# Feature rows split into three accumulated matmuls on a 42-wide one-hot, with the per-step order of PE, ACT and DVE rearranged

A Trainium2 kernel in raw Bass, reviewed for correctness before it was run.

## The reference

~~~python
import numpy as np
import jax
import jax.numpy as jnp
def _softmax(x, axis=-1):
    return jax.nn.softmax(x, axis=axis)
def _gelu(x):
    return jax.nn.gelu(x, approximate=True)
def _silu(x):
    return jax.nn.silu(x)
def _sigmoid(x):
    return jax.nn.sigmoid(x)
def _layernorm(x, axis=-1, eps=1e-05):
    m = jnp.mean(x, axis=axis, keepdims=True)
    v = jnp.var(x, axis=axis, keepdims=True)
    return (x - m) / jnp.sqrt(v + eps)
def _scatter_add(tgt, idx, src, axis=0):
    return tgt.at[idx].add(src)
def _segment_sum(src, seg, n):
    return jax.ops.segment_sum(src, seg, n)
kernel_name = 'mk_gnn_resnorm_d1_gnn_r32_1c1727'
def setup_inputs(seed: int=0):
    np.random.seed(seed)
    _w = jnp.asarray
    def _rec_inputs():
        import jax
        import jax.numpy as jnp
        _gk = jax.random.key(seed)
        x = -0.001812 + 1 * jax.random.normal(jax.random.fold_in(_gk, 1), (3125, 32), jnp.float32)
        _s = jax.random.randint(jax.random.fold_in(_gk, 2), (25000,), 0, 3125, jnp.int32)
        _d = jax.random.randint(jax.random.fold_in(_gk, 3), (25000,), 0, 3125, jnp.int32)
        _loop = jnp.arange(3125, dtype=jnp.int32)
        src = jnp.concatenate([_s, _d, _loop])
        dst = jnp.concatenate([_d, _s, _loop])
        _o = jnp.argsort(dst, stable=True)
        src = src[_o]
        dst = dst[_o]
        edge_attr_10 = jax.random.uniform(jax.random.fold_in(_gk, 12), (53125, 10), jnp.float32, 0.0, 0.999998)
        edge_attr_3 = 0.00158508 + 0.999651 * jax.random.normal(jax.random.fold_in(_gk, 13), (53125, 3), jnp.float32)
        edge_weight = jax.random.uniform(jax.random.fold_in(_gk, 14), (53125,), jnp.float32, 0.0, 0.999997)
        return (x, src, dst, edge_attr_10, edge_attr_3, edge_weight)
    x, src, dst, edge_attr_10, edge_attr_3, edge_weight = _rec_inputs()
    def _L0_gnn_setup():
        import jax, jax.numpy as jnp
        import numpy as np
        SQRT3 = 3.0 ** 0.5
        def _mlp(emb, w1, w2):
            h = jax.nn.relu(emb @ w1 / jnp.sqrt(jnp.float32(w1.shape[0])))
            return h @ w2 / jnp.sqrt(jnp.float32(w2.shape[0]))
        key = jax.random.key(seed)
        ks = jax.random.split(key, 10)
        N, E = (10000, 5000)
        x = jax.random.normal(ks[0], (N, 32), jnp.float32)
        edge_src = jax.random.randint(ks[1], (E,), 0, N)
        edge_dst = jax.random.randint(ks[2], (E,), 0, N)
        edge_vec = jax.random.normal(ks[3], (E, 3), jnp.float32)
        emb = jax.random.uniform(ks[4], (E, 10), jnp.float32)
        norm = jax.random.uniform(ks[5], (E,), jnp.float32)
        fc1_w1 = jax.random.normal(ks[6], (10, 16), jnp.float32)
        fc1_w2 = jax.random.normal(ks[7], (16, 512), jnp.float32)
        fc2_w1 = jax.random.normal(ks[8], (10, 16), jnp.float32)
        fc2_w2 = jax.random.normal(ks[9], (16, 384), jnp.float32)
        return dict(x=x, edge_src=edge_src, edge_dst=edge_dst, edge_vec=edge_vec, emb=emb, norm=norm, num_nodes=N, fc1_w1=fc1_w1, fc1_w2=fc1_w2, fc2_w1=fc2_w1, fc2_w2=fc2_w2)
    _L0_gnn_all = _L0_gnn_setup()
    _L0_gnn_in = {k: v for k, v in _L0_gnn_all.items() if k in ('fc1_w1', 'fc1_w2', 'fc2_w1', 'fc2_w2')}
    del _L0_gnn_all
    return {'x': x, 'src': src, 'dst': dst, 'edge_attr_10': edge_attr_10, 'edge_attr_3': edge_attr_3, 'edge_weight': edge_weight, 'L0_gnn_fc1_w1': _L0_gnn_in['fc1_w1'], 'L0_gnn_fc1_w2': _L0_gnn_in['fc1_w2'], 'L0_gnn_fc2_w1': _L0_gnn_in['fc2_w1'], 'L0_gnn_fc2_w2': _L0_gnn_in['fc2_w2']}
def reference(x, src, dst, edge_attr_10, edge_attr_3, edge_weight, L0_gnn_fc1_w1, L0_gnn_fc1_w2, L0_gnn_fc2_w1, L0_gnn_fc2_w2):
    import jax
    import jax.numpy as jnp
    def _L0_gnn_ref(x, edge_src, edge_dst, edge_vec, emb, norm, num_nodes, fc1_w1, fc1_w2, fc2_w1, fc2_w2):
        import jax, jax.numpy as jnp
        import numpy as np
        SQRT3 = 3.0 ** 0.5
        def _mlp(emb, w1, w2):
            h = jax.nn.relu(emb @ w1 / jnp.sqrt(jnp.float32(w1.shape[0])))
            return h @ w2 / jnp.sqrt(jnp.float32(w2.shape[0]))
        E = edge_vec.shape[0]
        r = edge_vec / jnp.linalg.norm(edge_vec, axis=1, keepdims=True)
        sh1 = SQRT3 * r
        xs, xd = (x[edge_src], x[edge_dst])
        s1 = jnp.concatenate([xs[:, :8], xd[:, :8]], axis=1)
        v1 = jnp.concatenate([xs[:, 8:].reshape(E, 8, 3), xd[:, 8:].reshape(E, 8, 3)], axis=1)
        w = _mlp(emb, fc1_w1, fc1_w2)
        Wss = w[:, 0:128].reshape(E, 16, 8)
        Wvv = w[:, 128:256].reshape(E, 16, 8)
        Wsv = w[:, 256:384].reshape(E, 16, 8)
        Wvs = w[:, 384:512].reshape(E, 16, 8)
        a1 = 1.0 / jnp.sqrt(32.0)
        vdot1 = jnp.einsum('euk,ek->eu', v1, sh1) / SQRT3
        s_t = a1 * (jnp.einsum('eu,euw->ew', s1, Wss) + jnp.einsum('eu,euw->ew', vdot1, Wvv))
        v_t = a1 * (jnp.einsum('eu,euw->ew', s1, Wsv)[:, :, None] * sh1[:, None, :] + jnp.einsum('euk,euw->ewk', v1, Wvs))
        w2 = _mlp(emb, fc2_w1, fc2_w2)
        Ass = w2[:, 0:64].reshape(E, 8, 8)
        Avv = w2[:, 64:128].reshape(E, 8, 8)
        Bss = w2[:, 128:192].reshape(E, 8, 8)
        Bvv = w2[:, 192:256].reshape(E, 8, 8)
        Csv = w2[:, 256:320].reshape(E, 8, 8)
        Cvs = w2[:, 320:384].reshape(E, 8, 8)
        a2 = 1.0 / jnp.sqrt(16.0)
        vdot2 = jnp.einsum('euk,ek->eu', v_t, sh1) / SQRT3
        scal = a2 * (jnp.einsum('eu,euw->ew', s_t, Ass) + jnp.einsum('eu,euw->ew', vdot2, Avv))
        gates = a2 * (jnp.einsum('eu,euw->ew', s_t, Bss) + jnp.einsum('eu,euw->ew', vdot2, Bvv))
        vecs = a2 * (jnp.einsum('eu,euw->ew', s_t, Csv)[:, :, None] * sh1[:, None, :] + jnp.einsum('euk,euw->ewk', v_t, Cvs))
        edge_out = jnp.concatenate([jnp.tanh(scal), (vecs * jnp.tanh(gates)[:, :, None]).reshape(E, 24)], axis=1)
        edge_out = edge_out * norm[:, None]
        return jax.ops.segment_sum(edge_out, edge_dst, num_segments=num_nodes)
    x = _layernorm(x + _L0_gnn_ref(x, src, dst, edge_attr_3, edge_attr_10, edge_weight, 3125, L0_gnn_fc1_w1, L0_gnn_fc1_w2, L0_gnn_fc2_w1, L0_gnn_fc2_w2), axis=-1)
    return x
_drawn_inputs = setup_inputs
def setup_inputs(seed=0):
    import zlib
    import numpy as np
    out = dict(_drawn_inputs(seed))
    spreads = {}
    factors = {}
    for name, (base, spread) in spreads.items():
        noise = np.random.default_rng([zlib.crc32(name.encode()), seed]).standard_normal(out[name].shape)
        drawn = base * np.exp(spread * noise) if base else spread * noise
        out[name] = jnp.asarray(drawn.astype(out[name].dtype))
    for name, factor in factors.items():
        out[name] = (out[name] * factor).astype(out[name].dtype)
    return out
~~~

## The kernel before

This version passed the check below.

Parts that the change does not touch are left out, as marked.

~~~python
import math
from contextlib import ExitStack
import concourse.bass as bass
from concourse import mybir
F32 = mybir.dt.float32
BF16 = mybir.dt.bfloat16
I32 = mybir.dt.int32
ALU = mybir.AluOpType
ACT = mybir.ActivationFunctionType
AX = mybir.AxisListType
N = 3125
E = 53125
D = 32
TE = 128
T = 4
BE = TE * T
NB = -(-E // BE)
EP = NB * BE
TILES = NB * T
WIN = 42
PARTS = 3
WK = PARTS * WIN
OH = 10
P = 125
NT = N // P
OC = 40
HID = 10
SB = 12
SUPERS = -(-NB // SB)
CHUNK = 32 * NT
CA = 16
TA = CA * T
HALVES = ((0, 13), (13, NT))
SQRT3 = math.sqrt(3.0)
EPS = 1e-5
def program(nc, xp, xt, src_t, dst_t, base_t, bases_row, emb, vec_t, wgt, w1, w2a, w2b, out):
    ctx = ExitStack()
    with ctx:
        def sb(name, shape, dt=F32):
            return ctx.enter_context(nc.sbuf_tensor(name, shape, dt))
        def sem(name):
            return ctx.enter_context(nc.semaphore(name))
        ident = sb("ident", [128, 128])
        ident_h = sb("ident_h", [128, 128], BF16)
        ones = sb("ones", [128, 1])
        warm = sb("warm", [128, 1])
        warmed = sb("warmed", [128, 1])
        iota_i = sb("iota_i", [128, P], I32)
        iota = sb("iota", [128, P])
        rank_i = sb("rank_i", [128, PARTS, WIN], I32)
        rank = sb("rank", [128, WK], BF16)
        strip_sum = sb("strip_sum", [128, D])
        sel_w = sb("sel_w", [128, 8])
        sel_g = sb("sel_g", [128, 4, 8])
        of_group = sb("of_group", [128, 4])
        of_part = sb("of_part", [128, 4])
        sum_m = sb("sum_m", [128, 4, 8])
        rep_m = sb("rep_m", [128, 4, 16, 8], BF16)
        less = [sb(f"less{n}", [128, 128], BF16) for n in range(2)]
        w_first = sb("w_first", [96, 2, 128], BF16)
        w_f = sb("w_f", [128, 128])
        w_z = sb("w_z", [128, 2, D])
        no_rows = sb("no_rows", [WIN, PARTS, D], BF16)
        src_i = sb("src_i", [128, TILES], I32)
        dst_i = sb("dst_i", [128, TILES], I32)
        dst_f = sb("dst_f", [128, TILES])
        base_i = sb("base_i", [128, NB], I32)
        base_f = sb("base_f", [128, NB])
        bases = sb("bases", [1, NB], I32)
        place = sb("place", [128, TILES], BF16)
        wgt_s = sb("wgt_s", [128, TILES])
        r4 = sb("r4", [128, TILES, 4])
        ext = sb("ext", [128, 1])
        misfits = sb("misfits", [1, 1], I32)
        e_dram = nc.dram_tensor("e_dram", (PARTS, NB * HID, BE), BF16, kind="Internal").ap()
        x_dram = nc.dram_tensor("x_dram", (PARTS, N + WIN, D), BF16, kind="Internal").ap()
        xs_r = [sb(f"xs{n}", [128, T, D]) for n in range(4)]
        window_r = [sb(f"window{n}", [WK, D], BF16) for n in range(3)]
        oh_r = [sb(f"oh{n}", [128, T, WK], BF16) for n in range(OH)]
        oht_r = [sb(f"oht{n}", [WK, BE], BF16) for n in range(2)]
        emb_r = [sb(f"emb{n}", [96, BE], BF16) for n in range(3)]
        e_in = sb("e_in", [SB * HID, BE])
        e_rest = sb("e_rest", [SB * HID, BE])
        e_part = sb("e_part", [SB * HID, PARTS, BE], BF16)
        fe_r = [sb(f"fe{n}", [128, T, 4, 32]) for n in range(2)]
        along = sb("along", [128, T, 3, 16])
        pair = sb("pair", [128, T, 16])
        f_r = [sb(f"f{n}", [128, BE]) for n in range(2)]
        h1_r = [sb(f"h1_{n}", [128, BE]) for n in range(2)]
        h2_r = [sb(f"h2_{n}", [128, BE]) for n in range(3)]
        p_s = sb("p_s", [128, 4, BE])
# ... lines 92 to 103 left out
        at = [20 * T * OC]
        def early(rows, size):
            first = at[0]
            at[0] += size
            assert at[0] <= NB * T * OC
            return late[0:rows, first:first + size]
        xt_s = early(P, NT * D).rearrange("p (m c) -> p m c", m=NT)
        x_rest = early(P, NT * D).rearrange("p (m c) -> p m c", m=NT)
        x_part = early(P, PARTS * NT * D // 2).bitcast(BF16).rearrange("p (n m c) -> p n m c", n=PARTS, m=NT)
        vt = early(128, 3 * TILES).rearrange("p (e k) -> p e k", k=3)
        n2_t = early(128, TILES)
        nrm_t = early(128, TILES)
        inv_t = early(128, TILES)
        tmp_t = early(128, TILES)
        place_f = early(128, TILES)
        bad = early(128, TILES)
        w1_s = early(96, 2 * 128).rearrange("p (n c) -> p n c", n=2)
        w1_mid = early(96, 128).bitcast(BF16).rearrange("p (n c) -> p n c", n=2)
        w2a_s = early(128, 2 * 128).rearrange("p (n c) -> p n c", n=2)
        xd = sb("xd", [128, T, D])
# ... lines 124 to 129 left out
        sq = sb("sq", [128, NT, D])
        st = sb("st", [128, 6, NT])
        ps = ctx.enter_context(nc.psum_tensor("ps", [128, 8, 512], F32))
        f_ps = ps[:, 4, :]
        s2_ps = ps[:, 5, :]
        h1_ps = ps[:, 5, :]
        rows_ps = ps[:, 4, 0:T * D].rearrange("p (t d) -> p t d", t=T)
        h2_ps = ps[:, 6, :]
        v_ps = ps[:, 7, :]
        node_ps = ps[:, 6, 0:WIN]
        oht_ps = ps[0:WK, 6, :].bitcast(BF16)[:, 0:BE]
        e_ps = ps[:, 7, :].rearrange("p (t g c) -> p t g c", t=T, g=4)
        src_loaded = sem("src_loaded")
        xt_loaded = sem("xt_loaded")
        vect_loaded = sem("vect_loaded")
        dst_loaded = sem("dst_loaded")
        bases_loaded = sem("bases_loaded")
# ... lines 147 to 228 left out
        STEPS = range(-5, NB + 6)
        @block.sync
        def _(sp):
            def load_window(m):
                if m >= 3:
                    sp.wait_ge(rows_done, m - 2)
                base = sp.value_load(bases[0:1, m:m + 1], min_val=0, max_val=N - 1)
                sp.dma_start(window_r[m % 3][:], x_dram[:, bass.ds(base, WIN), :]).then_inc(window_loaded[m % 3], 16)
            def load_emb(m):
                sp.wait_ge(e_stored, 16 * (m // SB + 1))
                if m >= 3:
                    sp.wait_ge(h2_done, m - 2)
                for first in (0, 32, 64):
                    sp.dma_start(emb_r[m % 3][first:first + PARTS * HID], e_dram[:, m * HID:m * HID + HID, :]
                                 ).then_inc(emb_loaded[m % 3], 16)
            def load_super(q):
                rows = min(SB, NB - SB * q) * HID
                if q >= 1:
                    sp.wait_ge(e_part_ready, PARTS * q)
                sp.dma_start(e_in[0:rows], emb[SB * HID * q:SB * HID * q + rows, :]).then_inc(e_loaded, 16)
            def store_super(q):
                rows = min(SB, NB - SB * q) * HID
                sp.wait_ge(e_part_ready, PARTS * (q + 1))
                sp.dma_start(e_dram[:, SB * HID * q:SB * HID * q + rows, :].rearrange("n r e -> r n e"), e_part[0:rows]
                             ).then_inc(e_stored, 16)
            sp.dma_start(src_i[:, 0:TA], src_t[:, 0:TA]).then_inc(src_loaded, 16)
            sp.dma_start(xt_s, xp.rearrange("(p m) c -> p m c", p=P)).then_inc(xt_loaded, 16)
            load_super(0)
            sp.dma_start(bases[:], bases_row).then_inc(bases_loaded, 16)
            sp.dma_start(w1_s, w1).then_inc(weights_loaded, 16)
            sp.dma_start(w2a_s, w2a).then_inc(weights_loaded, 16)
            sp.dma_start(w_z[:].rearrange("p n c -> p (n c)"), w2b).then_inc(weights_loaded, 16)
            sp.wait_ge(zeroed, 1)
            sp.dma_start(x_dram[:, N:N + WIN, :].rearrange("n m c -> m n c"), no_rows[:]).then_inc(x_stored, 16)
            for n in range(PARTS):
                sp.wait_ge(x_part_ready, n + 1)
                sp.dma_start(x_dram[n, 0:N, :].rearrange("(p m) c -> p m c", p=P), x_part[:, n, :, :]).then_inc(x_stored, 16)
            sp.wait_ge(bases_loaded, 16)
            sp.wait_ge(x_stored, 64)
            load_window(0)
            load_window(1)
            sp.wait_ge(emb_zeroed, 3)
            load_emb(0)
            load_window(2)
            load_emb(1)
# ... lines 274 to 294 left out
        def _(pool):
# ... lines 296 to 316 left out
            def rest_of_emb(q, n):
                rows = min(SB, NB - SB * q) * HID
                pool.wait_ge(e_part_ready, PARTS * q + n + 1)
                if n == 0:
                    nc.gpsimd.tensor_tensor(e_rest[0:rows], e_in[0:rows], e_part[0:rows, 0, :], ALU.subtract
# ... lines 322 to 330 left out
            def directions(m):
# ... lines 332 to 338 left out
                if m == CA:
                    pool.wait_ge(r4_ready, 2)
                nc.gpsimd.tensor_tensor(along[:], fe[:, :, 1:4, 0:16], r, ALU.mult).then_inc(fe_step, 1)
                nc.gpsimd.tensor_tensor(fe[:, :, 1:4, 16:32], fe[:, :, 0:1, 0:16].to_broadcast([128, T, 3, 16]), r,
                                        ALU.mult).then_inc(directed, 1)
                pool.wait_ge(fe_step, 2 * m + 1)
                nc.gpsimd.tensor_tensor(pair[:], along[:, :, 0, :], along[:, :, 1, :], ALU.add).then_inc(fe_step, 1)
                pool.wait_ge(fe_step, 2 * m + 2)
                nc.gpsimd.tensor_tensor(fe[:, :, 0, 16:32], pair[:], along[:, :, 2, :], ALU.add).then_inc(along_done, 1)
            nc.gpsimd.memset(no_rows[:], 0.0).then_inc(zeroed, 1)
            nc.gpsimd.memset(ones[:], 1.0).then_inc(pool_consts, 1)
            nc.gpsimd.memset(ident[:], 0.0).then_inc(pool_consts, 1)
            nc.gpsimd.iota(iota_i[:], pattern=[[1, P]], base=0, channel_multiplier=0).then_inc(pool_consts, 1)
            nc.gpsimd.iota(rank_i[:], pattern=[[0, PARTS], [1, WIN]], base=0, channel_multiplier=0).then_inc(pool_consts, 1)
            pool.wait_ge(pool_consts, 4)
            nc.gpsimd.affine_select(out=ident[:], in_=ident[:], compare_op=ALU.not_equal, fill=1.0, base=0,
                                    pattern=[[-1, 128]], channel_multiplier=1).then_inc(pool_consts, 1)
            for n in range(3):
                nc.gpsimd.memset(emb_r[n][:], 0.0).then_inc(emb_zeroed, 1)
            pool.wait_ge(src_loaded, 16)
            gather(0, 0, T)
# ... lines 360 to 400 left out
        def _(act):
            def tanhs(k):
                act.wait_ge(gsc_done, k + 1)
                nc.scalar.activation(eo_all[:, k, :, 0:16], gsc[:], ACT.Tanh).then_inc(tanh_done, 1)
            def copy_oht(m):
                act.wait_ge(oht_turned, m + 1)
                if m >= 2:
                    act.wait_ge(rows_done, m - 1)
                nc.scalar.copy(oht_r[m % 2][:], oht_ps).then_inc(oht_copied, 1)
            def copy_f(m):
                act.wait_ge(f_turned, m + 1)
                if m >= 2:
                    act.wait_ge(g_done, m - 1)
                nc.scalar.copy(f_r[m % 2][:], f_ps).then_inc(f_copied, 1)
            def copy_u(k):
                act.wait_ge(s2_done, k + 1)
                if k >= 2:
                    act.wait_ge(tr_done, k - 1)
                nc.scalar.copy(u_r[k % 2][:], s2_ps).then_inc(u_ready, 1)
            def copy_sources(m):
                act.wait_ge(gathered[m % 4], 16 * T * (m // 4 + 1))
                if m >= 2:
# ... lines 423 to 425 left out
            def copy_rows(m):
                act.wait_ge(rows_done, m + 1)
                if m >= 2:
                    act.wait_ge(f_turned, m - 1)
                nc.scalar.copy(fe_r[m % 2][:, :, :, 8:16], rows_ps.rearrange("p t (g u) -> p t g u", u=8)
                               ).then_inc(rows_copied, 1)
            def copy_one_hot(k):
                act.wait_ge(oh_made, k + 1)
                if k >= 2:
                    act.wait_ge(node_done, k - 1)
                nc.scalar.copy(ohs_r[k % 2][:], oh_r[k % OH][:, :, 0:WIN]).then_inc(ohs_ready, 1)
            def part_of_v(m, n):
                act.wait_ge(s1_step, 3 * m + n + 1)
                nc.scalar.copy(v_s[:], v_ps).then_inc(v_step, 1)
            def hidden_1(m):
                act.wait_ge(h1_done, m + 1)
                if m >= 2:
                    act.wait_ge(p_done, m - 1)
                nc.scalar.activation(h1_r[m % 2][:], h1_ps, ACT.Relu, scale=1.0 / math.sqrt(10.0)).then_inc(h1_ready, 1)
            def hidden_2(m):
                act.wait_ge(h2_done, m + 1)
                if m >= 3:
                    act.wait_ge(z_done, m - 2)
                nc.scalar.activation(h2_r[m % 3][:], h2_ps, ACT.Relu, scale=1.0 / math.sqrt(10.0)).then_inc(h2_ready, 1)
            def part_of_emb(q, n):
# ... lines 451 to 455 left out
                else:
                    act.wait_ge(e_rest_ready, q + 1)
                nc.scalar.copy(e_part[0:rows, n, :], (e_in if n == 0 else e_rest)[0:rows]).then_inc(e_part_ready, 1)
            def later_emb(i):
                if i >= 3 and i % SB == 3 and i // SB + 1 < SUPERS:
# ... lines 461 to 469 left out
            nc.scalar.activation(nrm_t[:, 0:TA], n2_t[:, 0:TA], ACT.Sqrt).then_inc(norm_ready, 1)
            for n in range(PARTS):
                if n == 0:
                    act.wait_ge(xt_loaded, 16)
                else:
                    act.wait_ge(x_rest_ready, n)
                nc.scalar.copy(x_part[:, n, :, :], xt_s if n == 0 else x_rest).then_inc(x_part_ready, 1)
                if n == 0:
                    part_of_emb(0, 0)
            part_of_emb(0, 1)
            act.wait_ge(e_part_ready, PARTS)
            act.dma_start(e_dram[:, 0:SB * HID, :].rearrange("n r e -> r n e"), e_part[0:SB * HID]).then_inc(e_stored, 16)
            for i in STEPS:
                if real(i + 4):
                    copy_oht(i + 4)
                if real(i - 4):
                    copy_one_hot(i - 4)
                if real(i + 3) and i >= 2:
                    copy_sources(i + 3)
                if real(i - 4):
                    tanhs(i - 4)
                if real(i):
                    part_of_v(i, 0)
                if real(i + 1):
                    hidden_1(i + 1)
                if real(i):
                    part_of_v(i, 1)
                if real(i + 1):
                    hidden_2(i + 1)
                if real(i + 3) and i < 2:
                    copy_sources(i + 3)
                if real(i + 3):
                    copy_rows(i + 3)
                if real(i):
                    part_of_v(i, 2)
                if real(i - 1):
                    copy_u(i - 1)
                if real(i + 2):
                    copy_f(i + 2)
                later_emb(i)
                if i == 2:
                    act.wait_ge(n2_ready, 2)
                    nc.scalar.activation(nrm_t[:, TA:TILES], n2_t[:, TA:TILES], ACT.Sqrt).then_inc(norm_ready, 1)
            nc.scalar.activation(warmed[:], warm[:], ACT.Sqrt)
            for n, (first, end) in enumerate(HALVES):
                act.wait_ge(nodes_turned, n + 1)
# ... lines 516 to 522 left out
        def _(dve):
            setup = [0]
            def link(ins):
                setup[0] += 1
                ins.then_inc(setup_step, 1)
                dve.wait_ge(setup_step, setup[0])
            def one_hot(m):
                nc.vector.tensor_tensor(oh_r[m % OH][:], rank[:].unsqueeze(1).to_broadcast([128, T, WK]),
                                        place[:, T * m:T * m + T].unsqueeze(2).to_broadcast([128, T, WK]),
                                        ALU.is_equal).then_inc(oh_made, 1)
            def rest_of_x(n):
                dve.wait_ge(x_part_ready, n + 1)
                nc.vector.tensor_tensor(x_rest, xt_s if n == 0 else x_rest, x_part[:, n, :, :], ALU.subtract).then_inc(x_rest_ready, 1)
            def directions(step, first, end):
                part = slice(first, end)
                if step == 0:
                    dve.wait_ge(vect_loaded, 16 if first == 0 else 32)
                    return nc.vector.tensor_tensor(r4[:, part, 1:4], vt[:, part], vt[:, part], ALU.mult)
                if step == 1:
                    return nc.vector.tensor_reduce(n2_t[:, part], r4[:, part, 1:4], AX.X, ALU.add)
                if step == 2:
                    dve.wait_ge(norm_ready, 1 if first == 0 else 2)
                    return nc.vector.reciprocal(inv_t[:, part], nrm_t[:, part])
                if step == 3:
# ... lines 547 to 553 left out
                return nc.vector.tensor_tensor(r4[:, part, 1:4], vt[:, part],
                                               inv_t[:, part].unsqueeze(2).to_broadcast([128, end - first, 3]), ALU.mult)
            nc.vector.memset(warm[:], 1.0).then_inc(warm_set, 1)
            nc.vector.memset(r4[:, :, 0:1], 1.0).then_inc(setup_step, 1)
            setup[0] += 1
            dve.wait_ge(pool_consts, 5)
            link(nc.vector.tensor_copy(ident_h[:], ident[:]))
            link(nc.vector.tensor_copy(rank[:], rank_i[:].rearrange("p n m -> p (n m)")))
            nc.vector.memset(acc[:], 0.0).then_inc(acc_zeroed, 1)
            link(directions(0, 0, TA))
            directions(1, 0, TA).then_inc(n2_ready, 1)
            for step in range(2, 7):
                link(directions(step, 0, TA))
            directions(7, 0, TA).then_inc(r4_ready, 1)
            rest_of_x(0)
            dve.wait_ge(dst_loaded, 32)
            link(nc.vector.tensor_copy(dst_f[:], dst_i[:]))
            link(nc.vector.tensor_copy(base_f[:], base_i[:]))
            dve.wait_ge(x_rest_ready, 1)
            rest_of_x(1)
            link(nc.vector.tensor_tensor(place_f.rearrange("p (b t) -> p b t", t=T), dst_f[:].rearrange("p (b t) -> p b t", t=T),
                                         base_f[:].unsqueeze(2).to_broadcast([128, NB, T]), ALU.subtract))
            nc.vector.tensor_copy(place[:], place_f).then_inc(place_ready, 1)
            dve.wait_ge(place_ready, 1)
            one_hot(0)
# ... lines 579 to 582 left out
            dve.wait_ge(misfit_sum, 1)
            nc.vector.tensor_copy(misfits[:], ps[0:1, 7, 0:1]).then_inc(misfits_ready, 1)
            nc.vector.tensor_copy(iota[:], iota_i[:]).then_inc(consts_ready, 1)
            link(nc.vector.tensor_reduce(strip_sum[:], ident[:].rearrange("p (g c) -> p c g", g=4), AX.X, ALU.add))
            nc.vector.tensor_scalar(centre[:], strip_sum[:], -1.0 / D, None, ALU.add).then_inc(consts_ready, 1)
            link(nc.vector.tensor_reduce(sel_w[:], ident[:].rearrange("p (j c) -> p c j", j=16), AX.X, ALU.add))
            link(nc.vector.memset(sum_m[:, 3:4, :], 0.0))
            nc.vector.tensor_copy(sum_m[:, 0:3, :], sel_w[:].unsqueeze(1).to_broadcast([128, 3, 8])).then_inc(consts_ready, 1)
            c1, c2 = 0.25 / math.sqrt(32.0), 1.0 / 16.0
            dve.wait_ge(weights_loaded, 48)
# ... lines 593 to 595 left out
            nc.vector.tensor_copy(w_first[32:64], w1_mid[32:64]).then_inc(weights_ready, 1)
            nc.vector.tensor_tensor(w_first[64:96], w1_s[64:96], w1_mid[64:96], ALU.subtract).then_inc(weights_ready, 1)
            link(nc.vector.tensor_scalar(w_f[:], w2a_s[:, 1, :], c1 * SQRT3, None, ALU.mult))
            nc.vector.scalar_tensor_tensor(out=w_f[:], in0=w2a_s[:, 0, :], scalar=c1, in1=w_f[:], op0=ALU.mult,
# ... lines 600 to 609 left out
            for g in range(4):
                link(nc.vector.tensor_scalar(sel_g[:, g, :], sel_w[:], of_group[:, g:g + 1], of_part[:, 0:1], ALU.mult, ALU.mult))
                nc.vector.tensor_copy(rep_m[:, g], sel_g[:, g, :].unsqueeze(1).to_broadcast([128, 16, 8])).then_inc(rep_step, 1)
            def products(m):
                dve.wait_ge(g_done, m + 1)
                dve.wait_ge(h1_ready, m + 1)
                nc.vector.tensor_tensor(p_s[:], ps[:, 0:4, :], h1_r[m % 2][:].unsqueeze(1).to_broadcast([128, 4, BE]),
                                        ALU.mult).then_inc(p_done, 1)
            def base_of(k):
                if k == 0:
                    dve.wait_ge(bases_loaded, 16)
                return dve.value_load(bases[0:1, k:k + 1], min_val=0, max_val=N - 1)
            def accumulate(k, base):
                dve.wait_ge(node_done, k + 1)
                if k == 0:
                    dve.wait_ge(acc_zeroed, 1)
                nodes = acc[:, bass.ds(base, WIN)]
                nc.vector.tensor_tensor(nodes, nodes, node_ps, ALU.add).then_inc(acc_done, 1)
            def gated(k):
                gates = eo_all[:, k, :, 0:16]
# ... lines 630 to 661 left out
                nc.vector.tensor_tensor(gsc[:], m2[:, :, 0, :], m2[:, :, 1, :], ALU.add).then_inc(gsc_done, 1)
            for i in STEPS:
                if i == NB + 4:
                    flag = dve.value_load(misfits[0:1, 0:1], min_val=0, max_val=EP)
                if real(i):
                    products(i)
                if real(i - 5):
                    accumulate(i - 5, base_of(i - 5))
                if real(i - 3):
                    gates(i - 3)
                if real(i - 1):
                    products2(i - 1)
                if real(i - 4):
                    gated(i - 4)
                if real(i - 3):
                    gate_sums(i - 3)
                if real(i - 4):
                    outputs(i - 4)
                if real(i + 5) and i + 5 >= 2:
                    one_hot(i + 5)
                for step, at_step in enumerate((0, 1, 3, 4, 5, 6, 7, 8)):
                    if i == at_step:
                        if step >= 1 and step != 2:
                            dve.wait_ge(r4_step, step if step < 2 else step - 1)
                        ins = directions(step, TA, TILES)
                        if step == 1:
# ... lines 688 to 692 left out
            with dve.If(flag):
                dve.wait_ge(acc_done, NB)
                nc.vector.memset(acc[:], 0.0).then_inc(fb_step, 1)
                dve.wait_ge(fb_step, 1)
                with dve.Fori(0, NB) as i:
                    nc.vector.tensor_copy(dst_w[:], dst_f[:, bass.ds(i * T, T)]).then_inc(fb_step, 1)
                    nc.vector.tensor_copy(eo_s, eo_all[:, bass.ds(i, 1), :, 8:OC].rearrange("p b t d -> p (b t) d")
                                          ).then_inc(fb_step, 1)
                    dve.wait_ge(fb_step, i * (2 + 2 * NT) + 3)
                    dve.sem_inc(fb_turn, 1)
                    with dve.Fori(0, NT) as m:
                        nc.vector.tensor_tensor(oh_w, iota[:].unsqueeze(1).to_broadcast([128, T, P]),
                                                dst_w[:].unsqueeze(2).to_broadcast([128, T, P]), ALU.is_equal).then_inc(fb_oh, 1)
                        dve.wait_ge(fb_oh, i * NT + m + 1)
                        nc.vector.tensor_scalar(dst_w[:], dst_w[:], -float(P), None, ALU.add).then_inc(fb_step, 1)
                        dve.wait_ge(fb_mm, i * NT + m + 1)
                        nodes = acc[0:D, bass.ds(m * P, P)]
                        nc.vector.tensor_tensor(nodes, nodes, ps[0:D, 0, 0:P], ALU.add).then_inc(fb_step, 1)
                        dve.wait_ge(fb_step, i * (2 + 2 * NT) + m * 2 + 5)
                nc.vector.engine_nop().then_inc(sums_ready, 1)
            with dve.Else():
                dve.wait_ge(acc_done, NB)
                nc.vector.engine_nop().then_inc(sums_ready, 1)
            turned = [0]
# ... lines 717 to 745 left out
        def _(pe):
            def turn_one_hot(m):
                pe.wait_ge(oh_made, m + 1)
                if m >= 1:
                    pe.wait_ge(oht_copied, m)
                if m >= 4:
                    pe.wait_ge(h2_ready, m - 3)
                if m >= 9:
                    pe.wait_ge(acc_done, m - 8)
                for t in range(T):
                    last = nc.tensor.transpose(oht_ps[:, TE * t:TE * t + TE], oh_r[m % OH][:, t, :], ident_h[:])
                last.then_inc(oht_turned, 1)
            def turn_features(m):
                pe.wait_ge(along_done, m + 1)
                pe.wait_ge(rows_copied, min(m + 2, NB))
                for t in range(T):
                    last = nc.tensor.transpose(f_ps[:, TE * t:TE * t + TE],
                                               fe_r[m % 2][:, t].rearrange("p g c -> p (g c)"), ident[:])
                last.then_inc(f_turned, 1)
            def sum_1(m):
                pe.wait_ge(p_done, m + 1)
                if m == 0:
# ... lines 768 to 770 left out
                for g in range(4):
                    last = nc.tensor.matmul(v_ps[32 * g:32 * g + 32], sum_m[:].rearrange("p n c -> p (n c)"), p_s[:, g, :],
                                            start=True, stop=True)
                last.then_inc(s1_step, 1)
            def less_part(m, n):
                pe.wait_ge(v_step, 3 * m + n + 1)
                nc.tensor.matmul(v_ps, less[n][:], v_s[:], start=False, stop=True, skip_group_check=True).then_inc(s1_step, 1)
            def sum_2(k):
                pe.wait_ge(z_done, k + 1)
                pe.wait_ge(h1_ready, min(k + 3, NB))
                for g in range(4):
                    last = nc.tensor.matmul(s2_ps[32 * g:32 * g + 32], w_z[:, min(g, 1), :], z_s[:, g, :],
                                            start=True, stop=True)
                last.then_inc(s2_done, 1)
            def over_nodes(k):
                pe.wait_ge(eo_done, k + 1)
                pe.wait_ge(h2_ready, min(k + 6, NB))
                for t in range(T):
                    last = nc.tensor.matmul(node_ps[32 * t:32 * t + 32], eo_all[:, k, t, 8:OC], ohs_r[k % 2][:, t, :],
                                            start=True, stop=True)
                last.then_inc(node_done, 1)
            def repeat(k):
                pe.wait_ge(p_done, min(k + 2, NB))
                pe.wait_ge(v_step, 3 * k + 3)
                for g in range(4):
                    last = nc.tensor.matmul(ps[:, g, :], rep_m[32 * g:32 * g + 32, g].rearrange("p j c -> p (j c)"), v_s[32 * g:32 * g + 32],
                                            start=True, stop=True)
                last.then_inc(rep_done, 1)
            def rows(m):
                pe.wait_ge(window_loaded[m % 3], 16 * (m // 3 + 1))
                pe.wait_ge(oht_copied, m + 1)
                if m == 1:
                    pe.wait_ge(rows_copied, 1)
                if m >= 2:
                    pe.wait_ge(f_copied, m - 1)
                for t in range(T):
                    last = nc.tensor.matmul(rows_ps[:, t, :], oht_r[m % 2][:, TE * t:TE * t + TE], window_r[m % 3][:],
                                            start=True, stop=True)
                last.then_inc(rows_done, 1)
            def turn(k):
                pe.wait_ge(u_ready, k + 1)
                pe.wait_ge(v_step, 3 * min(k + 3, NB))
                if k >= 1:
                    pe.wait_ge(e_free, k)
                for t in range(T):
                    last = nc.tensor.transpose(ps[:, 7, TE * t:TE * t + TE], u_r[k % 2][:, TE * t:TE * t + TE], ident[:])
                last.then_inc(tr_done, 1)
            def hidden(m):
                pe.wait_ge(emb_loaded[m % 3], 48 * (m // 3 + 1))
                pe.wait_ge(oht_copied, min(m + 4, NB))
                if m >= 3:
                    pe.wait_ge(u_ready, m - 2)
                nc.tensor.matmul(h1_ps, w_first[:, 0, :], emb_r[m % 3][:], start=True, stop=True).then_inc(h1_done, 1)
                nc.tensor.matmul(h2_ps, w_first[:, 1, :], emb_r[m % 3][:], start=True, stop=True).then_inc(h2_done, 1)
            def first_layer(m):
                pe.wait_ge(f_copied, m + 1)
                if m >= 2:
                    pe.wait_ge(z_done, m - 1)
                for g in range(4):
                    last = nc.tensor.matmul(ps[:, g, :], w_f[32 * g:32 * g + 32], f_r[m % 2][32 * g:32 * g + 32],
                                            start=True, stop=True)
                last.then_inc(g_done, 1)
            def misfits_of_all():
                pe.wait_ge(pool_consts, 5)
                pe.wait_ge(misfit_parts, 1)
                nc.tensor.matmul(ps[0:1, 7, 0:1], ext[:], ones[:], start=True, stop=True).then_inc(misfit_sum, 1)
            def keep_warm(n):
                for _ in range(n):
                    nc.tensor.matmul(ps[:, 0, 0:128], ident[:], ident[:], start=True, stop=True)
            def nodes_themselves():
                pe.wait_ge(nodes_loaded, 16)
                for h in range(2):
                    for g in range(4):
                        nc.tensor.matmul(ps[32 * g:32 * g + 32, 2 + h, 0:CHUNK // 2], centre[32 * g:32 * g + 32],
                                         xt_n[32 * g:32 * g + 32, h * CHUNK // 2:(h + 1) * CHUNK // 2], start=True, stop=False)
            for i in STEPS:
                if real(i - 1):
                    repeat(i - 1)
                if real(i + 4):
                    turn_one_hot(i + 4)
                if i == -4:
                    misfits_of_all()
                    keep_warm(8)
                if real(i):
                    sum_1(i)
                if real(i + 3):
                    rows(i + 3)
                if i == -3:
                    keep_warm(8)
                if i == -1:
                    pe.wait_ge(weights_ready, 4)
                    pe.wait_ge(misfits_ready, 1)
                    pe.wait_ge(consts_ready, 3)
                if real(i + 1):
                    hidden(i + 1)
                if real(i):
                    less_part(i, 0)
                if real(i + 1):
                    first_layer(i + 1)
                if real(i):
                    less_part(i, 1)
                if real(i - 4):
                    over_nodes(i - 4)
                if real(i - 1):
                    sum_2(i - 1)
                if real(i - 2):
                    turn(i - 2)
                if real(i + 2):
                    turn_features(i + 2)
                if i == NB:
                    flag = pe.value_load(misfits[0:1, 0:1], min_val=0, max_val=EP)
                    nodes_themselves()
                    keep_warm(4)
                if i == NB + 1:
                    keep_warm(8)
                if i in (NB + 2, NB + 3):
                    keep_warm(4)
            with pe.If(flag):
                with pe.Fori(0, NB) as i:
                    with pe.Fori(0, NT) as m:
                        pe.wait_ge(fb_oh, i * NT + m + 1)
                        for t in range(T):
                            last = nc.tensor.matmul(ps[0:D, 0, 0:P], eo_s[:, t, :], oh_w[:, t, :],
                                                    start=(t == 0), stop=(t == T - 1))
                        last.then_inc(fb_mm, 1)
            with pe.Else():
                pe.nop()
            pe.wait_ge(sums_ready, 1)
            for h in range(2):
                for g in range(4):
                    first = g * CHUNK + h * CHUNK // 2
                    last = nc.tensor.matmul(ps[32 * g:32 * g + 32, 2 + h, 0:CHUNK // 2], centre[:],
                                            acc[:, first:first + CHUNK // 2], start=False, stop=True)
            last.then_inc(nodes_summed, 1)
def kernel(x, src, dst, edge_attr_10, edge_attr_3, edge_weight,
           L0_gnn_fc1_w1, L0_gnn_fc1_w2, L0_gnn_fc2_w1, L0_gnn_fc2_w2):
# ... lines 907 to 925 left out
    w1[:, 0:PARTS * HID, 0] = np.tile(np.repeat(w11, 8, axis=1), (PARTS, 1))
    w1[:, 0:PARTS * HID, 1] = np.tile(np.repeat(w21, 8, axis=1), (PARTS, 1))
# ... lines 928 to 943 left out
    for name, a in given.items():
        a = np.ascontiguousarray(a)
        arrays[f"in_{name}"] = a
        args[name] = nc.dram_tensor(f"in_{name}", a.shape, mybir.dt.from_np(a.dtype), kind="ExternalInput").ap()
    args["out"] = nc.dram_tensor("out_y", (N, D), F32, kind="ExternalOutput").ap()
# ... lines 949 to 952 left out
~~~

## The change

The one-hot matrix shrinks from three copies of the 42-node window to one, so DVE builds, PE transposes and ACT copies a third of the data. The three bf16 parts of x now lie side by side in each DRAM row, so a window arrives in one contiguous load and `rows` sums the parts by accumulating three matmuls in PSUM. The step bodies on PE, ACT and DVE are also reordered. The hidden layer is split into two calls, `over_nodes` moves one step later, `tanhs` one step earlier, and the bank 6 waits are adapted so that engines wait less on each other.

~~~diff
--- before.py
+++ after.py
@@ -18,9 +18,8 @@
 EP = NB * BE
 TILES = NB * T
 WIN = 42
 PARTS = 3
-WK = PARTS * WIN
 OH = 10
 P = 125
 NT = N // P
 OC = 40
@@ -46,10 +45,10 @@
         warm = sb("warm", [128, 1])
         warmed = sb("warmed", [128, 1])
         iota_i = sb("iota_i", [128, P], I32)
         iota = sb("iota", [128, P])
-        rank_i = sb("rank_i", [128, PARTS, WIN], I32)
-        rank = sb("rank", [128, WK], BF16)
+        rank_i = sb("rank_i", [128, WIN], I32)
+        rank = sb("rank", [128, WIN], BF16)
         strip_sum = sb("strip_sum", [128, D])
         sel_w = sb("sel_w", [128, 8])
         sel_g = sb("sel_g", [128, 4, 8])
         of_group = sb("of_group", [128, 4])
@@ -59,9 +58,9 @@
         less = [sb(f"less{n}", [128, 128], BF16) for n in range(2)]
         w_first = sb("w_first", [96, 2, 128], BF16)
         w_f = sb("w_f", [128, 128])
         w_z = sb("w_z", [128, 2, D])
-        no_rows = sb("no_rows", [WIN, PARTS, D], BF16)
+        no_rows = sb("no_rows", [WIN, PARTS * D], BF16)
         src_i = sb("src_i", [128, TILES], I32)
         dst_i = sb("dst_i", [128, TILES], I32)
         dst_f = sb("dst_f", [128, TILES])
         base_i = sb("base_i", [128, NB], I32)
@@ -72,13 +71,13 @@
         r4 = sb("r4", [128, TILES, 4])
         ext = sb("ext", [128, 1])
         misfits = sb("misfits", [1, 1], I32)
         e_dram = nc.dram_tensor("e_dram", (PARTS, NB * HID, BE), BF16, kind="Internal").ap()
-        x_dram = nc.dram_tensor("x_dram", (PARTS, N + WIN, D), BF16, kind="Internal").ap()
+        x_dram = nc.dram_tensor("x_dram", (N + WIN, PARTS * D), BF16, kind="Internal").ap()
         xs_r = [sb(f"xs{n}", [128, T, D]) for n in range(4)]
-        window_r = [sb(f"window{n}", [WK, D], BF16) for n in range(3)]
-        oh_r = [sb(f"oh{n}", [128, T, WK], BF16) for n in range(OH)]
-        oht_r = [sb(f"oht{n}", [WK, BE], BF16) for n in range(2)]
+        window_r = [sb(f"window{n}", [WIN, PARTS, D], BF16) for n in range(3)]
+        oh_r = [sb(f"oh{n}", [128, T, WIN], BF16) for n in range(OH)]
+        oht_r = [sb(f"oht{n}", [WIN, BE], BF16) for n in range(2)]
         emb_r = [sb(f"emb{n}", [96, BE], BF16) for n in range(3)]
         e_in = sb("e_in", [SB * HID, BE])
         e_rest = sb("e_rest", [SB * HID, BE])
         e_part = sb("e_part", [SB * HID, PARTS, BE], BF16)
@@ -108,9 +107,9 @@
             assert at[0] <= NB * T * OC
             return late[0:rows, first:first + size]
         xt_s = early(P, NT * D).rearrange("p (m c) -> p m c", m=NT)
         x_rest = early(P, NT * D).rearrange("p (m c) -> p m c", m=NT)
-        x_part = early(P, PARTS * NT * D // 2).bitcast(BF16).rearrange("p (n m c) -> p n m c", n=PARTS, m=NT)
+        x_part = early(P, PARTS * NT * D // 2).bitcast(BF16).rearrange("p (m n c) -> p m n c", n=PARTS, m=NT)
         vt = early(128, 3 * TILES).rearrange("p (e k) -> p e k", k=3)
         n2_t = early(128, TILES)
         nrm_t = early(128, TILES)
         inv_t = early(128, TILES)
@@ -136,9 +135,9 @@
         rows_ps = ps[:, 4, 0:T * D].rearrange("p (t d) -> p t d", t=T)
         h2_ps = ps[:, 6, :]
         v_ps = ps[:, 7, :]
         node_ps = ps[:, 6, 0:WIN]
-        oht_ps = ps[0:WK, 6, :].bitcast(BF16)[:, 0:BE]
+        oht_ps = ps[0:WIN, 6, :].bitcast(BF16)[:, 0:BE]
         e_ps = ps[:, 7, :].rearrange("p (t g c) -> p t g c", t=T, g=4)
         src_loaded = sem("src_loaded")
         xt_loaded = sem("xt_loaded")
         vect_loaded = sem("vect_loaded")
@@ -232,9 +231,10 @@
             def load_window(m):
                 if m >= 3:
                     sp.wait_ge(rows_done, m - 2)
                 base = sp.value_load(bases[0:1, m:m + 1], min_val=0, max_val=N - 1)
-                sp.dma_start(window_r[m % 3][:], x_dram[:, bass.ds(base, WIN), :]).then_inc(window_loaded[m % 3], 16)
+                sp.dma_start(window_r[m % 3][:], x_dram[bass.ds(base, WIN), :].rearrange("m (n c) -> m n c", n=PARTS)
+                             ).then_inc(window_loaded[m % 3], 16)
             def load_emb(m):
                 sp.wait_ge(e_stored, 16 * (m // SB + 1))
                 if m >= 3:
                     sp.wait_ge(h2_done, m - 2)
@@ -258,14 +258,14 @@
             sp.dma_start(w1_s, w1).then_inc(weights_loaded, 16)
             sp.dma_start(w2a_s, w2a).then_inc(weights_loaded, 16)
             sp.dma_start(w_z[:].rearrange("p n c -> p (n c)"), w2b).then_inc(weights_loaded, 16)
             sp.wait_ge(zeroed, 1)
-            sp.dma_start(x_dram[:, N:N + WIN, :].rearrange("n m c -> m n c"), no_rows[:]).then_inc(x_stored, 16)
-            for n in range(PARTS):
-                sp.wait_ge(x_part_ready, n + 1)
-                sp.dma_start(x_dram[n, 0:N, :].rearrange("(p m) c -> p m c", p=P), x_part[:, n, :, :]).then_inc(x_stored, 16)
+            sp.dma_start(x_dram[N:N + WIN, :], no_rows[:]).then_inc(x_stored, 16)
+            sp.wait_ge(x_part_ready, PARTS)
+            sp.dma_start(x_dram[0:N, :].rearrange("(p m) c -> p m c", p=P), x_part.rearrange("p m n c -> p m (n c)")
+                         ).then_inc(x_stored, 16)
             sp.wait_ge(bases_loaded, 16)
-            sp.wait_ge(x_stored, 64)
+            sp.wait_ge(x_stored, 32)
             load_window(0)
             load_window(1)
             sp.wait_ge(emb_zeroed, 3)
             load_emb(0)
@@ -348,9 +348,9 @@
             nc.gpsimd.memset(no_rows[:], 0.0).then_inc(zeroed, 1)
             nc.gpsimd.memset(ones[:], 1.0).then_inc(pool_consts, 1)
             nc.gpsimd.memset(ident[:], 0.0).then_inc(pool_consts, 1)
             nc.gpsimd.iota(iota_i[:], pattern=[[1, P]], base=0, channel_multiplier=0).then_inc(pool_consts, 1)
-            nc.gpsimd.iota(rank_i[:], pattern=[[0, PARTS], [1, WIN]], base=0, channel_multiplier=0).then_inc(pool_consts, 1)
+            nc.gpsimd.iota(rank_i[:], pattern=[[1, WIN]], base=0, channel_multiplier=0).then_inc(pool_consts, 1)
             pool.wait_ge(pool_consts, 4)
             nc.gpsimd.affine_select(out=ident[:], in_=ident[:], compare_op=ALU.not_equal, fill=1.0, base=0,
                                     pattern=[[-1, 128]], channel_multiplier=1).then_inc(pool_consts, 1)
             for n in range(3):
@@ -432,9 +432,9 @@
             def copy_one_hot(k):
                 act.wait_ge(oh_made, k + 1)
                 if k >= 2:
                     act.wait_ge(node_done, k - 1)
-                nc.scalar.copy(ohs_r[k % 2][:], oh_r[k % OH][:, :, 0:WIN]).then_inc(ohs_ready, 1)
+                nc.scalar.copy(ohs_r[k % 2][:], oh_r[k % OH][:]).then_inc(ohs_ready, 1)
             def part_of_v(m, n):
                 act.wait_ge(s1_step, 3 * m + n + 1)
                 nc.scalar.copy(v_s[:], v_ps).then_inc(v_step, 1)
             def hidden_1(m):
@@ -472,41 +472,41 @@
                 if n == 0:
                     act.wait_ge(xt_loaded, 16)
                 else:
                     act.wait_ge(x_rest_ready, n)
-                nc.scalar.copy(x_part[:, n, :, :], xt_s if n == 0 else x_rest).then_inc(x_part_ready, 1)
+                nc.scalar.copy(x_part[:, :, n, :], xt_s if n == 0 else x_rest).then_inc(x_part_ready, 1)
                 if n == 0:
                     part_of_emb(0, 0)
             part_of_emb(0, 1)
             act.wait_ge(e_part_ready, PARTS)
             act.dma_start(e_dram[:, 0:SB * HID, :].rearrange("n r e -> r n e"), e_part[0:SB * HID]).then_inc(e_stored, 16)
             for i in STEPS:
-                if real(i + 4):
-                    copy_oht(i + 4)
-                if real(i - 4):
-                    copy_one_hot(i - 4)
-                if real(i + 3) and i >= 2:
-                    copy_sources(i + 3)
-                if real(i - 4):
-                    tanhs(i - 4)
                 if real(i):
                     part_of_v(i, 0)
                 if real(i + 1):
                     hidden_1(i + 1)
                 if real(i):
                     part_of_v(i, 1)
-                if real(i + 1):
-                    hidden_2(i + 1)
                 if real(i + 3) and i < 2:
                     copy_sources(i + 3)
                 if real(i + 3):
                     copy_rows(i + 3)
+                if real(i + 3) and i >= 2:
+                    copy_sources(i + 3)
+                if real(i + 4):
+                    copy_oht(i + 4)
                 if real(i):
                     part_of_v(i, 2)
+                if real(i - 3):
+                    tanhs(i - 3)
                 if real(i - 1):
                     copy_u(i - 1)
                 if real(i + 2):
                     copy_f(i + 2)
+                if real(i - 4):
+                    copy_one_hot(i - 4)
+                if real(i + 1):
+                    hidden_2(i + 1)
                 later_emb(i)
                 if i == 2:
                     act.wait_ge(n2_ready, 2)
                     nc.scalar.activation(nrm_t[:, TA:TILES], n2_t[:, TA:TILES], ACT.Sqrt).then_inc(norm_ready, 1)
@@ -526,14 +526,14 @@
                 setup[0] += 1
                 ins.then_inc(setup_step, 1)
                 dve.wait_ge(setup_step, setup[0])
             def one_hot(m):
-                nc.vector.tensor_tensor(oh_r[m % OH][:], rank[:].unsqueeze(1).to_broadcast([128, T, WK]),
-                                        place[:, T * m:T * m + T].unsqueeze(2).to_broadcast([128, T, WK]),
+                nc.vector.tensor_tensor(oh_r[m % OH][:], rank[:].unsqueeze(1).to_broadcast([128, T, WIN]),
+                                        place[:, T * m:T * m + T].unsqueeze(2).to_broadcast([128, T, WIN]),
                                         ALU.is_equal).then_inc(oh_made, 1)
             def rest_of_x(n):
                 dve.wait_ge(x_part_ready, n + 1)
-                nc.vector.tensor_tensor(x_rest, xt_s if n == 0 else x_rest, x_part[:, n, :, :], ALU.subtract).then_inc(x_rest_ready, 1)
+                nc.vector.tensor_tensor(x_rest, xt_s if n == 0 else x_rest, x_part[:, :, n, :], ALU.subtract).then_inc(x_rest_ready, 1)
             def directions(step, first, end):
                 part = slice(first, end)
                 if step == 0:
                     dve.wait_ge(vect_loaded, 16 if first == 0 else 32)
@@ -557,9 +557,9 @@
             nc.vector.memset(r4[:, :, 0:1], 1.0).then_inc(setup_step, 1)
             setup[0] += 1
             dve.wait_ge(pool_consts, 5)
             link(nc.vector.tensor_copy(ident_h[:], ident[:]))
-            link(nc.vector.tensor_copy(rank[:], rank_i[:].rearrange("p n m -> p (n m)")))
+            link(nc.vector.tensor_copy(rank[:], rank_i[:]))
             nc.vector.memset(acc[:], 0.0).then_inc(acc_zeroed, 1)
             link(directions(0, 0, TA))
             directions(1, 0, TA).then_inc(n2_ready, 1)
             for step in range(2, 7):
@@ -664,16 +664,18 @@
                 if i == NB + 4:
                     flag = dve.value_load(misfits[0:1, 0:1], min_val=0, max_val=EP)
                 if real(i):
                     products(i)
-                if real(i - 5):
-                    accumulate(i - 5, base_of(i - 5))
                 if real(i - 3):
                     gates(i - 3)
                 if real(i - 1):
                     products2(i - 1)
+                if real(i - 5):
+                    base = base_of(i - 5)
                 if real(i - 4):
                     gated(i - 4)
+                if real(i - 5):
+                    accumulate(i - 5, base)
                 if real(i - 3):
                     gate_sums(i - 3)
                 if real(i - 4):
                     outputs(i - 4)
@@ -803,10 +805,11 @@
                     pe.wait_ge(rows_copied, 1)
                 if m >= 2:
                     pe.wait_ge(f_copied, m - 1)
                 for t in range(T):
-                    last = nc.tensor.matmul(rows_ps[:, t, :], oht_r[m % 2][:, TE * t:TE * t + TE], window_r[m % 3][:],
-                                            start=True, stop=True)
+                    for n in range(PARTS):
+                        last = nc.tensor.matmul(rows_ps[:, t, :], oht_r[m % 2][:, TE * t:TE * t + TE],
+                                                window_r[m % 3][:, n, :], start=(n == 0), stop=(n == PARTS - 1))
                 last.then_inc(rows_done, 1)
             def turn(k):
                 pe.wait_ge(u_ready, k + 1)
                 pe.wait_ge(v_step, 3 * min(k + 3, NB))
@@ -814,14 +817,17 @@
                     pe.wait_ge(e_free, k)
                 for t in range(T):
                     last = nc.tensor.transpose(ps[:, 7, TE * t:TE * t + TE], u_r[k % 2][:, TE * t:TE * t + TE], ident[:])
                 last.then_inc(tr_done, 1)
-            def hidden(m):
+            def hidden_1(m):
                 pe.wait_ge(emb_loaded[m % 3], 48 * (m // 3 + 1))
-                pe.wait_ge(oht_copied, min(m + 4, NB))
                 if m >= 3:
                     pe.wait_ge(u_ready, m - 2)
                 nc.tensor.matmul(h1_ps, w_first[:, 0, :], emb_r[m % 3][:], start=True, stop=True).then_inc(h1_done, 1)
+            def hidden_2(m):
+                pe.wait_ge(oht_copied, min(m + 4, NB))
+                if m + 3 >= NB:
+                    pe.wait_ge(acc_done, m - 5)
                 nc.tensor.matmul(h2_ps, w_first[:, 1, :], emb_r[m % 3][:], start=True, stop=True).then_inc(h2_done, 1)
             def first_layer(m):
                 pe.wait_ge(f_copied, m + 1)
                 if m >= 2:
@@ -845,46 +851,48 @@
                                          xt_n[32 * g:32 * g + 32, h * CHUNK // 2:(h + 1) * CHUNK // 2], start=True, stop=False)
             for i in STEPS:
                 if real(i - 1):
                     repeat(i - 1)
-                if real(i + 4):
-                    turn_one_hot(i + 4)
+                if real(i):
+                    sum_1(i)
+                if real(i - 5):
+                    over_nodes(i - 5)
+                if real(i + 3):
+                    rows(i + 3)
                 if i == -4:
                     misfits_of_all()
                     keep_warm(8)
-                if real(i):
-                    sum_1(i)
-                if real(i + 3):
-                    rows(i + 3)
                 if i == -3:
                     keep_warm(8)
                 if i == -1:
                     pe.wait_ge(weights_ready, 4)
                     pe.wait_ge(misfits_ready, 1)
                     pe.wait_ge(consts_ready, 3)
                 if real(i + 1):
-                    hidden(i + 1)
+                    hidden_1(i + 1)
                 if real(i):
                     less_part(i, 0)
                 if real(i + 1):
                     first_layer(i + 1)
+                if real(i + 4):
+                    turn_one_hot(i + 4)
                 if real(i):
                     less_part(i, 1)
-                if real(i - 4):
-                    over_nodes(i - 4)
                 if real(i - 1):
                     sum_2(i - 1)
                 if real(i - 2):
                     turn(i - 2)
                 if real(i + 2):
                     turn_features(i + 2)
+                if real(i + 1):
+                    hidden_2(i + 1)
                 if i == NB:
                     flag = pe.value_load(misfits[0:1, 0:1], min_val=0, max_val=EP)
                     nodes_themselves()
                     keep_warm(4)
-                if i == NB + 1:
+                if i in (NB + 1, NB + 2):
                     keep_warm(8)
-                if i in (NB + 2, NB + 3):
+                if i == NB + 3:
                     keep_warm(4)
             with pe.If(flag):
                 with pe.Fori(0, NB) as i:
                     with pe.Fori(0, NT) as m:
~~~

## The check

The check is the build for the chip, then a run in the instruction-level simulator with its race detector on. The run must end, and the outputs must be finite and agree with the reference within bounds. The ways it can end:

A. it passes
B. a data race: two accesses to the same memory (SBUF, PSUM or DRAM) that nothing orders, a PSUM bank conflict among them
C. a semaphore race: a wait that different increments can meet, or an increment or clear that is not ordered with a wait and can change what the wait sees
D. deadlock or hang: instructions wait on each other for ever, whether the build finds the cycle, the simulator stops, or the run times out
E. NaN or inf turns up in an output or on the way
F. wrong values: finite, but they differ from the reference by more than the check allows
G. a read of memory that was never written or still holds another tile's data, or an access out of bounds
H. the build refuses the kernel: no space, an operand or instruction that the hardware rules do not allow, or a check of the builder such as low-precision accumulation
I. the chip stops the program with an error

## The review, before the run

Numbers used: NB = 104, and steps run from -5 to 109.

**Layouts, safe.** `x_part` is 1200 fp32 = 2400 bf16 = 25·3·32, and "p m n c -> p m (n c)" is contiguous. It matches `x_dram[0:N]` viewed as [125, 25, 96]. The window is [42, 3, 32], and base ≤ N-1 stays inside N+WIN rows. `rank`, `oh_r`, `oht_r` and `ohs_r` all agree on 42.

**x_dram, safe.** Two stores give 32, and SP waits `x_stored, 32` before any window load. The data store waits for all three `x_part_ready` increments.

**rows_ps, safe.** Each t opens and closes its three-matmul group before the next t starts. By the Trainium skill's "PSUM — Partial Sum Buffer", a start clears written-bits over the bank but not data, so finished columns survive. The three bf16 parts are summed in fp32.

**Bank 6, safe.** PE order in step i is `over_nodes(i-5)`, `turn_one_hot(i+4)`, `hidden_2(i+1)`.
- `over_nodes` waits `h2_ready` ≥ i+1, which is the previous h2 read.
- `turn_one_hot` waits `acc_done` ≥ i-4, which is `accumulate(i-5)`.
- `hidden_2` waits `oht_copied` ≥ i+5. Once no transpose is left, it waits `acc_done, m - 5` = i-4.
- In the drain, `accumulate(k-1)` precedes `outputs(k)` on DVE, so `eo_done` orders the next `over_nodes`.

**Banks 4, 5 and 0-3, safe.** The waits on `rows_copied`, `f_copied`, `u_ready`, `h1_ready`, `p_done` and `z_done` still name the right predecessor.

**Deadlock.** `tanhs(i-3)` waits for `gate_sums(i-3)` in the same step. That needs `over_nodes(i-5)`, which needs only ACT step i-1. PE reaches every later wait from ACT work that precedes it. No cycle appears in the shown code, startup included.

**oh_r reuse, safe.** `one_hot(i+5)` follows `accumulate(i-5)`. That implies `over_nodes(i-5)` and, through `h2_ready`, `copy_one_hot(i-5)`. The last such k is 93.

**ohs_r, least trust.** ACT writes `ohs_r[k % 2]` in `copy_one_hot(k)` and PE reads it in `over_nodes(k)`. That function waits only `eo_done, k + 1` and `h2_ready, min(k + 6, NB)`; it never waits `ohs_ready`.

Before the change, `copy_one_hot(k)` preceded `tanhs(k)` on ACT, so `tanh_done` leading to `eo_done` covered it for every k. Now `tanhs(k)` runs in ACT step k+3 and `copy_one_hot(k)` in step k+4. Only `h2_ready` is left, because `hidden_2(k+5)` follows the copy in step k+4.

That cover ends where `min` clips:
- k = 98: h2_ready ≥ 104 means `hidden_2(103)` in ACT step 102, after `copy_one_hot(98)`. Ordered.
- k = 99: the wait is again 104, still ACT step 102, but `copy_one_hot(99)` runs in step 103. `eo_done` ≥ 100 needs only `tanhs(99)`, also in step 102.
- PE's strongest other ACT wait by then is `v_step` ≥ 312, from `part_of_v(103, 2)`. It precedes `tanhs(100)`, `copy_u(102)` and `copy_one_hot(99)` in that step.

For k = 99 to 103 nothing shown orders the PE read after the ACT write. Engines synchronise only through semaphores (the Trainium skill, "Trainium Architecture — The Big Picture"), so this is an unordered SBUF write and read. The remaining escape is a wait on `ohs_ready` in an elided DVE body such as `outputs`. The increment on `directed` likewise has no waiter in its natural reader, `turn_features`, which suggests implied waits were dropped and their increments kept.

**Second doubt.** For i ≥ 2, `copy_sources` now follows `copy_rows`. If the elided head of Pool's `directions` waits only on `rows_copied`, `along` races with the source half of `fe_r`.

A 0.31, B 0.57, C 0.01, D 0.05, E 0.01, F 0.02, G 0.01, H 0.02, I 0.00

Forecast: B

## The result

The version failed with a data race.

~~~text
RaceCondition: Single-core race (core 0)
WRITE(ohs1) without proper synchronization with prior op READ(ohs1) which is PE instruction #4978, but this WRITE is only synchronized with PE instructions through #4969.
Prior Instruction I-23685 :  PE Matmult wait:S[h2_ready]>=104 out=[dt.float32@ps_set+3072:[[4096, 32], [1, 42]]] in=[dt.float32@ohs1_set:[[168, 128], [1, 42]], dt.float32@eo_all_set+15848:[[16640, 128], [1, 32]]] start_tensor_calc=True stop_tensor_calc=True tile_size=(128, 32) tile_position=(0, 0) 
Current Instruction I-12041 : ACT TensorCopy wait:S[node_done]>=98 out=[dt.float32@ohs1_set:[[168, 128], [1, 168]]] in=[dt.bfloat16@oh9_set:[[168, 128], [1, 168]]]  update:S[ohs_ready]++1
~~~

## The repair

A later version passed the same check. Against the failing version:

~~~diff
--- before.py
+++ after.py
@@ -780,18 +780,20 @@
             def sum_2(k):
                 pe.wait_ge(z_done, k + 1)
                 pe.wait_ge(h1_ready, min(k + 3, NB))
                 for g in range(4):
                     last = nc.tensor.matmul(s2_ps[32 * g:32 * g + 32], w_z[:, min(g, 1), :], z_s[:, g, :],
                                             start=True, stop=True)
                 last.then_inc(s2_done, 1)
             def over_nodes(k):
                 pe.wait_ge(eo_done, k + 1)
+                if k + 6 > NB:
+                    pe.wait_ge(ohs_ready, k + 1)
                 pe.wait_ge(h2_ready, min(k + 6, NB))
                 for t in range(T):
                     last = nc.tensor.matmul(node_ps[32 * t:32 * t + 32], eo_all[:, k, t, 8:OC], ohs_r[k % 2][:, t, :],
                                             start=True, stop=True)
                 last.then_inc(node_done, 1)
             def repeat(k):
                 pe.wait_ge(p_done, min(k + 2, NB))
                 pe.wait_ge(v_step, 3 * k + 3)
                 for g in range(4):
~~~

## Why

**The fault.** `copy_one_hot(k)` on ACT fills `ohs_r[k % 2]`, and `over_nodes(k)` on PE reads it. In the failing version PE waits only on `eo_done, k + 1` and `h2_ready, min(k + 6, NB)`. It never waits on `ohs_ready`, the semaphore that the copy increments.

Before the change the order came indirectly. Within ACT step i, `copy_one_hot(i - 4)` stood ahead of `tanhs(i - 4)`. So `tanh_done`, and through DVE `eo_done`, implied that the copy was finished, for every k.

The new ACT body has `tanhs(i - 3)` and, later in the same step, `copy_one_hot(i - 4)`. `tanhs(k)` now runs in ACT step k+3 and its copy in step k+4, so `eo_done` says nothing about the copy.

What remains is `h2_ready`. A value of k+6 means `hidden_2(k + 5)`, which follows `copy_one_hot(k)` in ACT step k+4. With NB = 104 that holds up to k = 98, where k+6 = 104. For k = 99 to 103, `min` clips the wait to 104, which ACT reaches in step 102. The copies for those k run in steps 103 to 107.

**The message.** Three fields of the ACT instruction give k = 99. It waits for `node_done` >= 98, which is k-1. It reads `oh9`, and 99 % 10 = 9. It writes `ohs1`, and 99 % 2 = 1.

The PE instruction reads `eo_all` at 15848. One k takes T·OC = 160 elements, and 160·99 + 8 = 15848. So it is the t = 0 matmul of `over_nodes(99)`, and its wait is the clipped `h2_ready` >= 104.

The read that should follow the copy ran ahead of it. The detector therefore reports a WRITE after an earlier READ. ACT's own wait, `node_done, k - 1`, names `over_nodes(97)`, the proper earlier reader of that buffer, and is right. A stronger ACT wait, for `over_nodes(99)`, would fix the wrong order in place (not run).

The numbers also fit the code. In PE step 103, `sum_2(102)` is the last thing that ACT waits for before the copy, through `copy_u(102)`. After it come four transposes of `turn(101)` and four matmuls of `repeat(103)`, then `over_nodes(99)`. That is a distance of nine, the same as 4969 to 4978, provided each call is one instruction and waits take no number; nothing printed settles that.

**The repair.** The two added lines, `if k + 6 > NB:` and `pe.wait_ge(ohs_ready, k + 1)`, make PE wait for the copy itself. The condition is true for k ≥ 99, exactly the trips where `min` clips. This cures the fault, because the read now follows the write that feeds it. The next write to the same buffer, `copy_one_hot(k + 2)`, already waits for `over_nodes(k)`.

Nothing else differs between the failing and the passing version. The narrower one-hot, the row-major `x_dram`, the three accumulated matmuls in `rows`, the split of `hidden` and all the reorderings stay in the passing version.

**Not settled.** The run stopped at k = 99. That k = 100 to 103 are unordered too follows from the code as printed, not from a run. The values that the failing version would have produced were not compared.

## On a chip

It could do harm: if PE reached `over_nodes(99)` first, as in the simulator, it would multiply by the one-hot left from k = 97 and add that batch's edges to wrong nodes, finite and with no error. This rests on the code and on the Trainium skill's page "Trainium Architecture — The Big Picture", which says engines synchronise only through semaphores; no chip run is shown, and how often the order would flip there is open.

## The review in hindsight

The review named the fault, its first trip and the letter. The deciding step was to ask, for `ohs_r`, which wait on PE implies the ACT copy, and then to put the last trips into numbers: "k = 99: the wait is again 104, still ACT step 102, but `copy_one_hot(99)` runs in step 103." The tool's `node_done` >= 98, `oh9` and `h2_ready` >= 104 confirm that trip. The comparison with the old ACT order, where the copy preceded `tanhs(k)`, also explains why the earlier version passed.

It held back for "a wait on `ohs_ready` in an elided DVE body such as `outputs`". Those lines are left out, so the caution was fair. The run shows that no such wait orders k = 99.

The second doubt, that `along` might race with the source half of `fe_r`, did not hold: the repaired version keeps that order of `copy_rows` and `copy_sources` and passes.

## What to carry to other kernels

When work is reordered on one engine, list every read elsewhere that was ordered only by a later instruction's semaphore on that engine, and check that the new order still implies it. Evaluate a clipped wait such as `min(k + 6, NB)` at the last trips, since a cover that holds in the steady state can end in the drain. A semaphore that is incremented but not waited on by the buffer's reader is a good place to start. When a detector names a write after a read, work out which trip each belongs to; the read may be the one that came too early.
